# A change to a kernel

A Trainium2 kernel in Tile for eight cores. Each change is traced through the code before it is run; then its result is given, and at the end why.

## The inputs

From the reference program:

~~~python
kernel_name = 'mk_seq_postln_d1_jaxref_r8_c134c4'
~~~

The reference program's inputs, by name, type and shape, before any split over the cores:

~~~text
L0_attn_x: bfloat16 [4, 512, 256]
L0_attn_w_q: bfloat16 [256, 2048]
L0_attn_b_q: bfloat16 [2048]
L0_attn_w_down: bfloat16 [256, 64]
L0_attn_b_down: bfloat16 [64]
L0_attn_w_up: bfloat16 [64, 1024]
L0_attn_b_up: bfloat16 [1024]
L0_attn_w_o: bfloat16 [2048, 256]
L0_attn_b_o: bfloat16 [256]
L0_attn_qn_w: bfloat16 [128]
L0_attn_kn_w: bfloat16 [128]
L0_attn_gate_w: bfloat16 [16, 128, 128]
L0_attn_gate_b: bfloat16 [16, 128]
L0_ffn_w1: bfloat16 [1024, 256]
L0_ffn_b1: bfloat16 [1024]
L0_ffn_w2: bfloat16 [256, 1024]
L0_ffn_b2: bfloat16 [256]
~~~

## The kernel

This version passes the check below.

~~~python
import math
import numpy as np
import ml_dtypes
from concourse import bass, mybir
F32 = mybir.dt.float32
BF16 = mybir.dt.bfloat16
I32 = mybir.dt.int32
ACT = mybir.ActivationFunctionType
ALU = mybir.AluOpType
AX = mybir.AxisListType
H, KV, D, T, NQ, C = 16, 4, 128, 512, 256, 256
KCOL = [0, 256, 448, 576, 640]
QOFF = [0, 64, 128, 192]
def input_shard_spec():
    return {"L0_attn_x": (("core_a", "core_b"), None, None)}
def _bf(a):
    return np.ascontiguousarray(a).astype(ml_dtypes.bfloat16)
def _tables():
    pos = np.arange(T, dtype=np.float64)
    inv = 1.0 / 10000.0 ** (np.arange(0, D, 2, dtype=np.float64) / D)
    j = np.arange(D) // 2
    ang = inv[(2 * j) % 64][:, None] * pos[None, :]
    cos = np.cos(ang)
    sgn = np.where(np.arange(D) % 2 == 0, 1.0, -1.0)[:, None]
    sin = np.sin(ang) * sgn
    ktab = np.concatenate([cos, sin], 1)
    start = 2.0 ** (-2.0 ** (-(math.log2(H) - 3)))
    slopes = [start * start ** i for i in range(H)]
    i = np.arange(NQ)
    kk = np.arange(128)
    dist = 2 * i[None, :] - kk[:, None]
    alibi = np.stack([np.where(dist >= -1, np.exp(-s * np.maximum(dist, -1)), 0.0) for s in slopes], 1)
    par_tabs = []
    for par in range(2):
        q = 2 * i + par
        k = np.arange(T)
        caus = np.where(k[None, :] <= q[:, None], 0.0, -1e30)
        eye = (k[None, :] == q[:, None]).astype(np.float64)
        par_tabs.append(np.concatenate(
            [caus[:128, :256], caus[128:], eye[:128, :256], eye[128:],
             cos[:, par::2], sin[:, par::2]], 1))
    ptab = np.stack(par_tabs)
    swap = np.zeros((128, 128))
    swap[np.arange(128), np.arange(128) ^ 1] = 1.0
    msel = np.zeros((128, 128))
    mdup = np.zeros((128, 128))
    for p in range(128):
        msel[p if p < 64 else (p - 64) ^ 1, p] = 1.0
        mdup[p % 64, p] = 1.0
        mdup[64 + p % 64, p] = 1.0
    misc = np.concatenate([np.eye(128), swap, msel, mdup], 1)
    sw64 = np.arange(64) ^ 1
    ksel = np.concatenate([cos[:64], sin[sw64]], 0)
    qsel = np.stack([np.concatenate([cos[:64, par::2], sin[sw64][:, par::2]], 0) for par in range(2)])
    oneh = np.zeros((16, 16, 128))
    for a in range(16):
        oneh[a, a, :] = 1.0
    return ktab, alibi, ptab, misc, oneh, ksel, qsel
def kernel(tc, ins, outs):
    nc = tc.nc
    x = ins["L0_attn_x"]
    g = {k.replace("L0_attn_", "").replace("L0_ffn_", "f_"): v for k, v in ins.items()}
    out = outs[0]
    ktab_n, alibi_n, ptab_n, misc_n, oneh_n, ksel_n, qsel_n = _tables()
    ktab_d = nc.inline_tensor(_bf(ktab_n), name="c_ktab")
    alibi_d = nc.inline_tensor(_bf(alibi_n), name="c_alibi")
    ptab_d = nc.inline_tensor(_bf(ptab_n), name="c_ptab")
    misc_d = nc.inline_tensor(_bf(misc_n), name="c_misc")
    oneh_d = nc.inline_tensor(_bf(oneh_n), name="c_oneh")
    ksel_d = nc.inline_tensor(np.ascontiguousarray(ksel_n, dtype=np.float32), name="c_ksel")
    qsel_d = nc.inline_tensor(np.ascontiguousarray(qsel_n, dtype=np.float32), name="c_qsel")
    pid = nc.partition_id()
    par = pid % 2
    import contextlib
    es = contextlib.ExitStack()
    with es:
        cst = es.enter_context(tc.sbuf_pool(name="cst", bufs=1))
        wk = es.enter_context(tc.sbuf_pool(name="wk", bufs=2))
        pbig = es.enter_context(tc.psum_pool(name="pbig", bufs=2))
        psm = es.enter_context(tc.psum_pool(name="psm", bufs=3))
        def big(name):
            return pbig.tile([128, 4, 256], F32, name=name, tag="big")
        def sm(name, shape, dt=F32):
            return psm.tile(shape, dt, name=name, tag="sm")
        ones = cst.tile([128, 512], BF16, name="ones")
        nc.vector.memset(ones[:].bitcast(F32), float(np.array([0x3F803F80], np.uint32).view(np.float32)[0]))
        keep = psm.tile([128, 512], F32, name="sums", tag="keep", bufs=1)
        def warm(n, dst=None):
            for _ in range(n):
                nc.tensor.matmul(keep[:, 64:512] if dst is None else dst, ones[:, 0:128], ones[:, 0:448], start=True, stop=True)
        ET = mybir.EngineType
        with tc.manual_schedule(engines={ET.PE, ET.Activation, ET.Pool}):
            wqsel = cst.tile([128, 3, 128], BF16, name="wqsel")
            nc.vector.memset(wqsel[:, 2, :], 0.0)
            xt = cst.tile([128, 4, C], BF16, name="xt")
            nc.sync.dma_start(out=xt[:], in_=x[0].rearrange("(n p) c -> p n c", p=128))
            misc = cst.tile([128, 4, 128], BF16, name="misc")
            nc.scalar.dma_start(out=misc[:], in_=misc_d[:, :].rearrange("p (a b) -> p a b", a=4))
            xq = cst.tile([128, 2, C], BF16, name="xq")
            nc.gpsimd.dma_start(out=xq[:], in_=x[0].rearrange("(t p two) c -> two p t c", two=2, p=128)[bass.ds(par, 1)].squeeze(0))
            wdn = cst.tile([128, 2, 64], BF16, name="wdn")
            nc.sync.dma_start(out=wdn[:], in_=g["w_down"][:, :].rearrange("(n p) c -> p n c", p=128))
            bdn = cst.tile([64, 1], BF16, name="bdn")
            nc.scalar.dma_start(out=bdn[:], in_=g["b_down"][:].unsqueeze(1))
            wup = cst.tile([65, 1024], BF16, name="wup")
            nc.sync.dma_start(out=wup[0:64, :], in_=g["w_up"][:, :])
            nc.scalar.dma_start(out=wup[64:65, :], in_=g["b_up"][:].unsqueeze(0))
            nw = cst.tile([128, 2], BF16, name="nw")
            nc.gpsimd.dma_start(out=nw[:, 1:2], in_=g["kn_w"][:].unsqueeze(1))
            nc.gpsimd.dma_start(out=nw[:, 0:1], in_=g["qn_w"][:].unsqueeze(1))
            wq_r = g["w_q"][:, :].rearrange("(n p) c -> p n c", p=128)
            nc.sync.dma_start(out=wqsel[:, 0:2, 0:64], in_=wq_r[:, :, 0:64])
            nc.scalar.dma_start(out=wqsel[0:1, 2, 0:64], in_=g["b_q"][0:64].unsqueeze(0))
            nc.scalar.preload_act_table(ACT.Sqrt)
            kself = cst.tile([128, T], F32, name="kself")
            nc.sync.dma_start(out=kself[:], in_=ksel_d[:, :])
            qself = cst.tile([128, NQ], F32, name="qself", tag="qself")
            nc.gpsimd.dma_start(out=qself[:], in_=qsel_d[bass.ds(par, 1), :, :].squeeze(0))
            ptab = cst.tile([128, 2048], BF16, name="ptab")
            nc.gpsimd.dma_start(out=ptab[:, 0:768], in_=ptab_d[bass.ds(par, 1), :, 0:768].squeeze(0))
            wq = cst.tile([128, 2, 2048], BF16, name="wq", tag="wq")
            bq = cst.tile([128, 2048], BF16, name="bq", tag="bq")
            nc.vector.memset(bq[:].bitcast(F32), 0.0)
            nc.sync.dma_start(out=wq[:, :, 0:512], in_=wq_r[:, :, 0:512])
            nc.sync.dma_start(out=bq[0:1, :], in_=g["b_q"][:].unsqueeze(0))
            ktab = cst.tile([128, 2, T], BF16, name="ktab")
            nc.sync.dma_start(out=ktab[:], in_=ktab_d[:, :].rearrange("p (a b) -> p a b", a=2))
            for c4 in range(1, 4):
                nc.sync.dma_start(out=wq[:, :, c4 * 512:(c4 + 1) * 512], in_=wq_r[:, :, c4 * 512:(c4 + 1) * 512])
            nc.gpsimd.dma_start(out=ptab[:, 768:2048], in_=ptab_d[bass.ds(par, 1), :, 768:2048].squeeze(0))
            oneh = cst.tile([16, 16, 128], BF16, name="oneh")
            nc.sync.dma_start(out=oneh[:], in_=oneh_d[:, :, :])
            w1 = cst.tile([128, 8, C], BF16, name="w1")
            w2 = cst.tile([128, 2, 1024], BF16, name="w2")
            alibi = cst.tile([128, H, 256], BF16, name="alibi", tag="alibi")
            gw = cst.tile([128, H, D], BF16, name="gw")
            wo = cst.tile([128, H, C], BF16, name="wo")
            gbr = cst.tile([16, 128], BF16, name="gbr")
            rows = cst.tile([128, 1536], BF16, name="rows")
            def late_loads():
                nc.vector.memset(w1[0:1, 0, 0:1], 0.0)
                nc.sync.dma_start(out=w1[:], in_=g["f_w1"][:, :].rearrange("(n p) c -> p n c", p=128))
                nc.sync.dma_start(out=w2[:], in_=g["f_w2"][:, :].rearrange("(n p) c -> p n c", p=128))
                nc.sync.dma_start(out=alibi[:], in_=alibi_d[:, :, :])
                nc.sync.dma_start(out=gw[:], in_=g["gate_w"][:, :, :].rearrange("h d e -> d h e"))
                nc.sync.dma_start(out=gbr[:], in_=g["gate_b"][:, :])
                nc.sync.dma_start(out=wo[:], in_=g["w_o"][:, :].rearrange("(h p) c -> p h c", p=128))
                nc.sync.dma_start(out=rows[0:1, 0:1024], in_=g["f_b1"][:].unsqueeze(0))
                nc.sync.dma_start(out=rows[0:1, 1024:1280], in_=g["f_b2"][:].unsqueeze(0))
                nc.sync.dma_start(out=rows[0:1, 1280:1536], in_=g["b_o"][:].unsqueeze(0))
            ident = misc[:, 0, :]
            swap = misc[:, 1, :]
            cb = cst.tile([128, 4], F32, name="cb")
            nc.vector.memset(cb[:, 0:1], -30.0)
            nc.vector.memset(cb[:, 1:2], 1e-6)
            nc.vector.memset(cb[:, 2:3], 1e-5)
            neg30, eps6, eps5, junk = cb[:, 0:1], cb[:, 1:2], cb[:, 2:3], cb[:, 3:4]
            onesf = cst.tile([128, 128], F32, name="onesf")
            nc.vector.memset(onesf[:], 1.0)
            lat = cst.tile([65, T], BF16, name="lat")
            nc.vector.memset(lat[64:65, :], 1.0)
            v1 = cst.tile([128, 4, KV, 129], BF16, name="v1")
            nc.gpsimd.memset(v1[:, :, :, 128:129], 1.0)
            def touch(func, dep):
                nc.scalar.activation(junk, dep, func, scale=0.0)
            def swapped(dst, src):
                d = dst.rearrange("p (j two) -> p j two", two=2)
                v = src.rearrange("p (j two) -> p j two", two=2)
                nc.gpsimd.tensor_copy(out=d[:, :, 0], in_=v[:, :, 1])
                nc.gpsimd.tensor_copy(out=d[:, :, 1], in_=v[:, :, 0])
            wsel = cst.tile([65, 128], BF16, name="wsel")
            nc.gpsimd.tensor_copy(out=wsel[:, 0:64], in_=wup[:, 0:64])
            swapped(wsel[:, 64:128], wup[:, 0:64])
            mdupf = cst.tile([128, 128], F32, name="mdupf")
            nc.gpsimd.tensor_copy(out=mdupf[:], in_=misc[:, 3, :])
            for c in range(3):
                swapped(wqsel[:, c, 64:128], wqsel[:, c, 0:64])
            nc.gpsimd.memset(rows[:].bitcast(F32), 0.0)
            warm(8)
            xT = cst.tile([128, 2, T], BF16, name="xT")
            xTp = sm("xTp", [128, 2, T], BF16)
            for c in range(2):
                for n in range(4):
                    nc.tensor.transpose(xTp[:, c, n * 128:(n + 1) * 128], xt[:, n, c * 128:(c + 1) * 128], ident)
                nc.vector.tensor_copy(out=xT[:, c, :], in_=xTp[:, c, :])
            warm(2)
            lat_lo = cst.tile([64, T], BF16, name="lat_lo")
            latp = sm("latp", [64, T])
            for c in range(2):
                nc.tensor.matmul(latp[:], wdn[:, c, :], xT[:, c, :], start=(c == 0), stop=(c == 1))
            nc.vector.tensor_scalar(lat[0:64, :], latp[:], bdn[:], None, ALU.add)
            nc.vector.scalar_tensor_tensor(lat_lo[:], latp[:], bdn[:], lat[0:64, :], ALU.add, ALU.subtract)
            xqT = cst.tile([128, 2, NQ], BF16, name="xqT")
            xqTp = sm("xqTp", [128, 2, NQ], BF16)
            for n in range(2):
                for c in range(2):
                    nc.tensor.transpose(xqTp[:, c, n * 128:(n + 1) * 128], xq[:, n, c * 128:(c + 1) * 128], ident)
            nc.vector.tensor_copy(out=xqT[:], in_=xqTp[:])
            idf = cst.tile([128, 128], F32, name="idf")
            nc.vector.tensor_copy(out=idf[:], in_=ident)
            krr = cst.tile([128, KV, 2, T], BF16, name="krr")
            kw = cst.tile([128, 2, T], BF16, name="kw", tag="kw")
            ssk = cst.tile([128, 16], F32, name="ssk")
            rks = cst.tile([128, 16], F32, name="rks")
            rk = cst.tile([128, 16], F32, name="rk")
            ssq = keep[:, 0:32].rearrange("p (a b) -> p a b", a=2)
            sskp = keep[:, 32:48]
            nwsp = keep[:, 48:50]
            ksb = cst.tile([128, KV, T], BF16, name="ksb", tag="ksb")
            ksq = {}
            def k_sq(kv):
                q = wk.tile([128, T], BF16, name="sqk", bufs=4)
                if kv == 0:
                    nc.scalar.activation(q[:], kp01v[:, 0:512], ACT.Square)
                else:
                    nc.gpsimd.tensor_tensor(q[:], ksb[:, kv, :], ksb[:, kv, :], ALU.mult)
                ksq[kv] = q
            def k_sumsq(kv):
                for K in range(4):
                    nc.tensor.matmul(sskp[:, kv * 4 + K:kv * 4 + K + 1], ksq[kv][:, K * 128:(K + 1) * 128], ones[:, 0:1], start=True, stop=True)
            def k_norm(kvs):
                sl = slice(kvs[0] * 4, kvs[-1] * 4 + 4)
                nc.scalar.activation(ssk[:, sl], sskp[:, sl], ACT.Sqrt, bias=eps6, scale=1.0 / D)
                nc.vector.reciprocal(rk[:, sl], ssk[:, sl])
                nc.vector.tensor_scalar(rks[:, sl], rk[:, sl], 1.0 / (30.0 * math.sqrt(D)), None, ALU.mult)
            kb = {}
            def k_tab(kv):
                b1 = wk.tile([128, T], BF16, name="kb1", bufs=4)
                b2 = wk.tile([128, T], BF16, name="kb2", bufs=4)
                nc.gpsimd.tensor_tensor(b1[:], ksb[:, kv, :], kw[:, 0, :], ALU.mult)
                nc.gpsimd.tensor_tensor(b2[:], ksb[:, kv, :], kw[:, 1, :], ALU.mult)
                kb[kv] = (b1, b2)
            def k_rope(kv):
                b1, b2 = kb[kv]
                for j, (u, w) in enumerate([(b1, b2), (b2, b1)]):
                    r1 = sm("r1", [128, T])
                    nc.tensor.matmul(r1[:], ident, u[:], start=True, stop=False)
                    nc.tensor.matmul(r1[:], swap, w[:], start=False, stop=True)
                    if kv < 4:
                        nc.scalar.copy(krr[:, kv, j, :], r1[:])
                    else:
                        nc.vector.tensor_copy(out=krr[:, kv, j, :], in_=r1[:])
            qsa = cst.tile([128, 16, NQ], BF16, name="qsa", tag="qsa")
            qss = [qsa[:, 4 * i:4 * i + 4, :] for i in range(4)]
            qps, sqs = {}, {}
            def q_mm(kv):
                qp = big("qp")
                for h in range(4):
                    hc = slice((kv * 4 + h) * 128, (kv * 4 + h + 1) * 128)
                    for c in range(2):
                        nc.tensor.matmul(qp[:, h, :], wq[:, c, hc], xqT[:, c, :], start=(c == 0), stop=False)
                    nc.tensor.matmul(qp[:, h, :], bq[:, hc], ones[:, 0:256], start=False, stop=True)
                qps[kv] = qp
            def q_out(kv):
                nc.scalar.copy(qss[kv], qps[kv][:])
            def q_sq(kv):
                sq = wk.tile([128, 4, NQ], BF16, name="sq")
                nc.vector.tensor_tensor(sq[:], qss[kv], qss[kv], ALU.mult)
                sqs[kv] = sq
            def q_sumsq(kv):
                for h in range(4):
                    for t in range(2):
                        hh = kv * 4 + h
                        nc.tensor.matmul(ssq[:, t, hh:hh + 1], sqs[kv][:, h, t * 128:(t + 1) * 128], ones[:, 0:1], start=True, stop=True)
            rqTs = []
            def q_rms(half):
                sd = wk.tile([128, 2, 8], F32, name="sdq")
                nc.scalar.activation(sd[:], ssq[:, :, half * 8:half * 8 + 8], ACT.Sqrt, bias=eps6, scale=1.0 / D)
                rq = wk.tile([128, 2, 8], F32, name="rq")
                nc.vector.reciprocal(rq[:], sd[:])
                return rq
            def q_rT(rq):
                rqT = wk.tile([8, 256], BF16, name="rqT")
                rqTp = sm("rqTp", [8, 256])
                for t in range(2):
                    nc.tensor.transpose(rqTp[:, t * 128:(t + 1) * 128], rq[:, t, :], idf[:])
                nc.vector.tensor_copy(out=rqT[:], in_=rqTp[:])
                rqTs.append(rqT)
            def v_proj(K):
                vp = sm("vp", [128, 4, 128])
                nc.tensor.matmul(vp[:], lat[:, K * 128:(K + 1) * 128], wup[:, 512:1024], start=True, stop=True)
                nc.scalar.copy(v1[:, K, :, 0:128], vp[:])
            warm(1)
            kzp = sm("kzp", [128, T])
            nc.tensor.matmul(kzp[:], wsel[:], lat[:], start=True, stop=False)
            kp23 = big("kp23")
            kp23v = kp23[:].rearrange("p a b -> p (a b)")
            for kv in (2, 3):
                nc.tensor.matmul(kp23v[:, (kv - 2) * 512:(kv - 1) * 512], wup[:, kv * 128:(kv + 1) * 128], lat[:], start=True, stop=True)
            v_proj(0)
            nc.tensor.matmul(kzp[:], wsel[0:64, :], lat_lo[:], start=False, stop=True)
            kp01 = big("kp01")
            kp01v = kp01[:].rearrange("p a b -> p (a b)")
            nc.tensor.matmul(kp01v[:, 0:512], wup[:, 0:128], lat[:], start=True, stop=False)
            nc.tensor.matmul(kp01v[:, 0:512], wup[0:64, 0:128], lat_lo[:], start=False, stop=True)
            nc.tensor.matmul(kp01v[:, 512:1024], wup[:, 128:256], lat[:], start=True, stop=True)
            nc.tensor.matmul(nwsp, misc[:, 2, :], nw[:], start=True, stop=True)
            q0p = sm("q0p", [128, NQ])
            for c in range(2):
                nc.tensor.matmul(q0p[:], wqsel[:, c, :], xqT[:, c, :], start=(c == 0), stop=False)
            nc.tensor.matmul(q0p[:], wqsel[:, 2, :], ones[:, 0:256], start=False, stop=True)
            nc.scalar.copy(ksb[:, 2:4, :].rearrange("p a b -> p (a b)"), kp23v)
            v_proj(1)
            k_sq(0)
            nc.scalar.copy(ksb[:, 0:2, :].rearrange("p a b -> p (a b)"), kp01v)
            nws = cst.tile([128, 2], F32, name="nws")
            nc.vector.tensor_copy(out=nws[:], in_=nwsp)
            zq = cst.tile([128, NQ], F32, name="zq")
            nc.vector.scalar_tensor_tensor(zq[:], q0p[:], nws[:, 0:1], qself[:], ALU.mult, ALU.mult)
            kz = cst.tile([128, T], F32, name="kz")
            nc.vector.scalar_tensor_tensor(kz[:], kzp[:], nws[:, 1:2], kself[:], ALU.mult, ALU.mult)
            q_mm(0)
            k_sq(2)
            k_sq(3)
            k_sumsq(0)
            k_norm([0])
            qrp = sm("qrp", [128, NQ])
            nc.tensor.matmul(qrp[:], mdupf[:], zq[:], start=True, stop=True)
            rkd = wk.tile([128, 4, 128], F32, name="rkd", bufs=1)
            nc.vector.tensor_tensor(rkd[:], idf[:].unsqueeze(1).to_broadcast([128, 4, 128]), rk[:, 0:4].unsqueeze(2).to_broadcast([128, 4, 128]), ALU.mult)
            qrd = cst.tile([128, NQ], F32, name="qrd")
            nc.vector.tensor_copy(out=qrd[:], in_=qrp[:])
            nc.vector.tensor_scalar(kw[:], ktab[:], nw[:, 1:2], None, ALU.mult)
            late_loads()
            sel = []
            W = [256, 512]
            CO = [0, 256]
            rb0 = cst.tile([128, T], F32, name="rb0")
            def sel_rb():
                rb0p = sm("rb0p", [128, T])
                nc.tensor.matmul(rb0p[:], onesf[:], rkd[:].rearrange("p a b -> p (a b)"), start=True, stop=True)
                nc.scalar.copy(rb0[:], rb0p[:])
            def sel_scores():
                spb = big("spb")
                for t in range(2):
                    w = W[t]
                    sp = spb[:, 2 * t:2 * t + 2, :].rearrange("p a b -> p (a b)")[:, 0:w]
                    nc.tensor.matmul(sp, qrd[:, t * 128:(t + 1) * 128], kz[:, 0:w], start=True, stop=False)
                    nc.tensor.matmul(sp, ident, ptab[:, CO[t]:CO[t] + w], start=False, stop=True)
                for t in range(2):
                    w = W[t]
                    s = cst.tile([128, w], F32, name=f"s_{t}")
                    nc.vector.tensor_tensor(s[:], spb[:, 2 * t:2 * t + 2, :].rearrange("p a b -> p (a b)")[:, 0:w], rb0[:, 0:w], ALU.mult)
                    sel.append(s)
            work = [cst.tile([128, W[t]], F32, name=f"work_{t}") for t in range(2)]
            m8 = [cst.tile([128, 8], F32, name=f"m8_{t}") for t in range(2)]
            def topk_steps():
                for r in range(8):
                    for t in range(2):
                        nc.vector.max(m8[t][:], (sel[t] if r == 0 else work[t])[:])
                    yield
                    if r < 7:
                        for t in range(2):
                            nc.vector.match_replace(work[t][:], m8[t][:], (sel[t] if r == 0 else work[t])[:], -3e38)
                        yield
            tk = topk_steps()
            def topk(n):
                for _ in range(n):
                    next(tk, None)
            sab = cst.tile([128, 4], F32, name="sab")
            wthr = cst.tile([128, 2, 2], F32, name="wthr")
            def w_abs(wi, c):
                w = [w1, w2][wi]
                neg = wk.tile([128, 1024], BF16, name="wabs", bufs=1)
                nc.scalar.activation(neg[:], w[:].rearrange("p a b -> p (a b)")[:, c * 1024:(c + 1) * 1024], ACT.Abs, accum_out=sab[:, wi * 2 + c:wi * 2 + c + 1])
            q_out(0)
            q_sq(0)
            k_tab(0)
            k_sq(1)
            q_mm(1)
            q_out(1)
            q_sq(1)
            k_tab(1)
            k_tab(2)
            k_tab(3)
            q_mm(2)
            q_out(2)
            q_sq(2)
            q_sumsq(0)
            q_mm(3)
            q_sumsq(1)
            rq01 = q_rms(0)
            k_sumsq(2)
            k_sumsq(3)
            k_sumsq(1)
            k_norm([1, 2, 3])
            q_out(3)
            q_sq(3)
            qw = cst.tile([128, 2, NQ], BF16, name="qw")
            nc.vector.tensor_scalar(qw[:], ptab[:, 1536:2048].rearrange("p (a b) -> p a b", a=2), nw[:, 0:1], None, ALU.mult)
            q_rT(rq01)
            q_sumsq(2)
            sel_rb()
            v_proj(2)
            aa, es_, ths, rbs, qns = {}, {}, {}, {}, {}
            def q_bcast(kv):
                rbs[kv] = []
                for hp in range(2):
                    rbp = sm("rbp", [128, 2, NQ])
                    for h in range(2):
                        nc.tensor.matmul(rbp[:, h, :], oneh[0:8, kv % 2 * 4 + hp * 2 + h, :], rqTs[kv // 2][:], start=True, stop=True)
                    rbs[kv].append(rbp)
            def q_norm(kv):
                qn = wk.tile([128, 4, NQ], BF16, name="qn")
                for hp in range(2):
                    nc.vector.tensor_tensor(qn[:, hp * 2:hp * 2 + 2, :], rbs[kv][hp][:], qss[kv][:, hp * 2:hp * 2 + 2, :], ALU.mult)
                a1 = wk.tile([128, 4, NQ], BF16, name="a1", bufs=4)
                a2 = wk.tile([128, 4, NQ], BF16, name="a2", bufs=4)
                nc.vector.tensor_tensor(a1[:], qn[:], qw[:, 0:1, :].to_broadcast([128, 4, NQ]), ALU.mult)
                (nc.gpsimd if kv == 1 else nc.vector).tensor_tensor(a2[:], qn[:], qw[:, 1:2, :].to_broadcast([128, 4, NQ]), ALU.mult)
                aa[kv] = (a1, a2)
            def score(kv, part):
                a1, a2 = aa[kv]
                if part == 0 and kv not in es_:
                    es_[kv] = wk.tile([128, 4, 640], BF16, name="e", bufs=4)
                scp = big("scp")
                flat = scp[:].rearrange("p a b -> p (a b)")
                views = {}
                for K in [(0,), (1,), (2, 3)][part]:
                    n = 256 - 64 * K
                    if K < 2:
                        view = scp[:, :, 0:n]
                    else:
                        view = flat[:, (K - 2) * 512:(K - 2) * 512 + 4 * n].rearrange("p (h q) -> p h q", h=4)
                    for j, a in enumerate([a1, a2]):
                        hs = 2 if K < 2 else 4
                        for hp in range(0, 4, hs):
                            nc.tensor.matmul(view[:, hp:hp + hs, :], krr[:, kv, j, K * 128:(K + 1) * 128], a[:, hp:hp + hs, QOFF[K]:], start=(j == 0), stop=(j == 1))
                    views[K] = view
                for K, view in views.items():
                    nc.scalar.activation(es_[kv][:, :, KCOL[K]:KCOL[K + 1]], view, ACT.Tanh, scale=rks[:, kv * 4 + K:kv * 4 + K + 1])
            def expo(kv):
                e = es_[kv]
                for c0, c1 in [(0, 256), (256, 640)]:
                    nc.scalar.activation(e[:, :, c0:c1], e[:, :, c0:c1], ACT.Exp, bias=neg30, scale=30.0)
            def weigh(kv, eng=None):
                e = es_[kv]
                for K in range(4):
                    n = 256 - 64 * K
                    (nc.gpsimd if eng is None or (eng == "split" and K == 0) else nc.vector).tensor_tensor(e[:, :, KCOL[K]:KCOL[K + 1]], e[:, :, KCOL[K]:KCOL[K + 1]], alibi[:, kv * 4:kv * 4 + 4, 0:n], ALU.mult)
            maskT = cst.tile([128, 640], BF16, name="maskT")
            mb = maskT[:].unsqueeze(1).to_broadcast([128, 4, 640])
            terns = {}
            def w_thr():
                sabp = sm("sabp", [128, 2])
                for c in range(2):
                    nc.tensor.matmul(sabp[:], onesf[:], sab[:].rearrange("p (w c) -> p c w", w=2)[:, c, :], start=(c == 0), stop=(c == 1))
                for j, sgn in enumerate([1.0, -1.0]):
                    nc.vector.tensor_scalar(wthr[:, j, :], sabp[:], sgn * 0.5 / (1024 * 256), sgn * 0.5e-8, ALU.mult, [ALU.max, ALU.min][j])
            def w_tern(wi, step):
                wf = [w1, w2][wi][:].rearrange("p a b -> p (a b)")
                if step == 0:
                    terns[wi] = wk.tile([128, 2048], BF16, name="wneg", bufs=2)
                    nc.vector.tensor_scalar(terns[wi][:], wf, wthr[:, 1, wi:wi + 1], None, ALU.is_lt)
                else:
                    nc.vector.tensor_scalar(wf, wf, wthr[:, 0, wi:wi + 1], None, ALU.is_gt)
                    nc.gpsimd.tensor_tensor(wf, wf, terns[wi][:], ALU.subtract)
                    terns[wi] = wf
            def w_trans(wi, half):
                tern = terns[wi]
                tp = sm("wtp", [128, 1024], BF16)
                for b in range(8):
                    if wi == 0:
                        blk = tern[:, b * 256 + half * 128:b * 256 + half * 128 + 128]
                    else:
                        fb = half * 4 + b // 2
                        eh = b % 2
                        blk = tern[:, eh * 1024 + fb * 128:eh * 1024 + fb * 128 + 128]
                    nc.tensor.transpose(tp[:, b * 128:(b + 1) * 128], blk, ident)
                return tp
            def w_copy(wi, half, tp):
                if wi == 1:
                    nc.vector.tensor_copy(out=wT[wi][:, half * 1024:(half + 1) * 1024], in_=tp[:])
                else:
                    nc.scalar.copy(wT[wi][:, half * 1024:(half + 1) * 1024], tp[:])
            def mask():
                mTp = sm("mTp", [128, 768], BF16)
                mq = []
                for t in range(2):
                    thr = cst.tile([128, 1], F32, name=f"thr_{t}")
                    nc.vector.tensor_scalar(thr[:], m8[t][:, 7:8], -1e20, None, ALU.max)
                    mq.append(thr)
                for t in range(2):
                    m = cst.tile([128, W[t]], BF16, name=f"mq_{t}")
                    nc.vector.scalar_tensor_tensor(m[:], sel[t][:], mq[t][:], ptab[:, 768 + CO[t]:768 + CO[t] + W[t]], ALU.is_ge, ALU.max)
                    mq[t] = m
                for mcol, (t, K) in enumerate([(0, 0), (1, 0), (0, 1), (1, 1), (1, 2), (1, 3)]):
                    nc.tensor.transpose(mTp[:, mcol * 128:(mcol + 1) * 128], mq[t][:, K * 128:(K + 1) * 128], ident)
                nc.vector.tensor_copy(out=maskT[:, 0:256], in_=mTp[:, 0:256])
                nc.vector.tensor_copy(out=maskT[:, 256:576], in_=mTp[:, 320:640])
                nc.vector.tensor_copy(out=maskT[:, 576:640], in_=mTp[:, 704:768])
            yrs, yns, yTs, gps, gts, ygs, dens = {}, {}, {}, {}, {}, {}, {}
            rdA = cst.tile([128, KV, 8], F32, name="rdA")
            den = {}
            def a_mask(kv, eng=None):
                (eng or nc.vector).tensor_tensor(es_[kv][:], es_[kv][:], mb, ALU.mult)
            def a_av(kv):
                p = es_[kv]
                yp = big("yp")
                ya = yp[:].rearrange("p (t a) b -> p t (a b)", t=2)[:, :, 0:387].rearrange("p t (h d) -> p t h d", h=3)
                yb = sm("yb", [128, 2, 129])
                for half in range(2):
                    for t in range(2):
                        for h in range(4):
                            for K in [range(1 + 2 * t), [1 + 2 * t]][half]:
                                q0 = max(QOFF[K], t * 128)
                                c0 = KCOL[K] + q0 - QOFF[K]
                                m = t * 128 + 128 - q0
                                dst = ya[128 - m:, t, h, :] if h < 3 else yb[128 - m:, t, :]
                                nc.tensor.matmul(dst, p[:, h, c0:c0 + m], v1[:, K, kv, :], start=(K == 0 and (h == 0 or (h == 3 and t == 0))), stop=(half == 1), skip_group_check=True)
                yrs[kv] = (ya, yb[:])
            def a_norm(kv):
                ya, yb = yrs[kv]
                rd = rdA[:, kv, :].rearrange("p (t h) -> p t h", t=2)
                nc.vector.reciprocal(rd[:, :, 0:3], ya[:, :, :, 128])
                nc.vector.reciprocal(rd[:, :, 3], yb[:, :, 128])
                yn = wk.tile([128, 2, 4, 128], BF16, name="yn")
                nc.vector.tensor_tensor(yn[:, :, 0:3, :], ya[:, :, :, 0:128], rd[:, :, 0:3].unsqueeze(3).to_broadcast([128, 2, 3, 128]), ALU.mult)
                nc.vector.tensor_tensor(yn[:, :, 3, :], yb[:, :, 0:128], rd[:, :, 3:4].to_broadcast([128, 2, 128]), ALU.mult)
                yns[kv] = yn
            def a_tr(kv):
                yTp = sm("yTp", [128, 4, 256], BF16)
                for t in range(2):
                    for h in range(4):
                        nc.tensor.transpose(yTp[:, h, t * 128:(t + 1) * 128], yns[kv][:, t, h, :], ident)
                yT = wk.tile([128, 4, 256], BF16, name="yT", bufs=4)
                if kv > 0:
                    nc.vector.tensor_copy(out=yT[:], in_=yTp[:])
                else:
                    nc.scalar.copy(yT[:], yTp[:])
                yTs[kv] = yT
            def a_gate(kv, fill=0):
                gp = big("gp")
                gt = wk.tile([128, 4, 256], BF16, name="gt", tag="sq")
                for _ in range(fill):
                    nc.tensor.matmul(gp[:, 0:2, :], ones[:, 0:128], ones[:], start=True, stop=True)
                for h in range(4):
                    nc.tensor.matmul(gp[:, h, :], gw[:, kv * 4 + h, :], yTs[kv][:, h, :], start=True, stop=True)
                for h in range(4):
                    hh = kv * 4 + h
                    nc.scalar.activation(gt[:, h, :], gp[:, h, :], ACT.Sigmoid, bias=gbT[:, hh:hh + 1])
                gts[kv] = gt
            def a_yg(kv):
                yg = wk.tile([128, 4, 256], BF16, name="yg")
                nc.vector.tensor_tensor(yg[:], gts[kv][:], yTs[kv][:], ALU.mult)
                ygs[kv] = yg
            def a_out(kv, ts=(0, 1)):
                for t in ts:
                    for h in range(4):
                        nc.tensor.matmul(oacc[:, t, :], ygs[kv][:, h, t * 128:(t + 1) * 128], wo[:, kv * 4 + h, :],
                                         start=False, stop=(kv == 3 and h == 3), skip_group_check=True)
            q_bcast(0)
            q_norm(0)
            k_rope(0)
            q_sumsq(3)
            rq23 = q_rms(1)
            touch(ACT.Exp, ssk[:, 15:16])
            sel_scores()
            v_proj(3)
            score(0, 0)
            q_bcast(1)
            q_norm(1)
            score(0, 1)
            k_rope(1)
            score(0, 2)
            q_rT(rq23)
            expo(0)
            weigh(0)
            score(1, 0)
            q_bcast(2)
            q_norm(2)
            score(1, 1)
            k_rope(2)
            score(1, 2)
            expo(1)
            weigh(1)
            score(2, 0)
            q_bcast(3)
            q_norm(3)
            gbT = cst.tile([128, 16], F32, name="gbT")
            gbp = sm("gbp", [128, 16], BF16)
            nc.tensor.transpose(gbp[:], gbr[:], ident[0:16, 0:16])
            nc.vector.tensor_copy(out=gbT[:], in_=gbp[:])
            score(2, 1)
            k_rope(3)
            score(2, 2)
            expo(2)
            weigh(2)
            score(3, 0)
            warm(5)
            score(3, 1)
            warm(9)
            w_abs(0, 0)
            score(3, 2)
            warm(3)
            expo(3)
            topk(20)
            mask()
            touch(ACT.Sigmoid, es_[3][:, 3, 639:640])
            warm(5)
            oacc = psm.tile([128, 2, 256], F32, name="oacc", tag="keep", bufs=1)
            for t in range(2):
                nc.tensor.matmul(oacc[:, t, :], ident, xq[:, t, :], start=(t == 0), stop=False, skip_group_check=True)
                nc.tensor.matmul(oacc[:, t, :], ones[:, 0:128], rows[:, 1280:1536], start=False, stop=False, skip_group_check=True)
            wTa = cst.tile([128, 2, 2048], BF16, name="wTa", tag="qsa")
            wT = [wTa[:, 0, :], wTa[:, 1, :]]
            w1T = wT[0].rearrange("p (c f) -> p c f", c=2)
            w2T = wT[1].rearrange("p (f e) -> p f e", f=8)
        with tc.manual_schedule(engines={ET.PE, ET.Activation, ET.Pool, ET.DVE}):
            a_mask(0)
            a_av(0)
            a_mask(1)
            a_mask(2)
            w_abs(0, 1)
            w_abs(1, 0)
            w_abs(1, 1)
            weigh(3)
            a_av(1)
            a_norm(0)
            a_norm(1)
            a_mask(3, nc.gpsimd)
            a_tr(0)
            a_av(2)
            a_norm(2)
            a_gate(0)
            a_tr(1)
            w_thr()
            w_tern(0, 0)
            a_tr(2)
            a_gate(1)
            w_tern(0, 1)
            a_av(3)
            a_yg(0)
            a_gate(2)
            a_norm(3)
            a_out(0)
            a_yg(1)
            a_tr(3)
            a_out(1, (0,))
            a_gate(3)
            a_out(1, (1,))
            a_yg(2)
            w_tern(1, 0)
            w_tern(1, 1)
            okc = cst.tile([128, 1], F32, name="okc")
            okb = cst.tile([128, KV, 8], F32, name="okb")
            nc.vector.tensor_scalar(okb[:], rdA[:], 1e30, None, ALU.is_le)
            nc.vector.tensor_reduce(okc[:], okb[:].rearrange("p a b -> p (a b)"), AX.X, ALU.add)
            a_out(2)
            touch(ACT.Sqrt, gts[3][:, 3, 255:256])
            w_copy(0, 0, w_trans(0, 0))
            a_yg(3)
            okp = sm("okp", [1, 1])
            nc.tensor.matmul(okp[:], okc[:], onesf[:, 0:1], start=True, stop=True)
            oki = cst.tile([1, 1], I32, name="oki")
            nc.vector.tensor_copy(out=oki[:], in_=okp[:])
            a_out(3)
            w_copy(0, 1, w_trans(0, 1))
            mine = cst.tile([128, 512], BF16, name="mine")
            def finish():
                def ln_stats(srcs, nm, eps):
                    mv = wk.tile([128, 2, 2], F32, name=nm + "_mv")
                    for t in range(2):
                        st = wk.tile([128, 6], F32, name=nm + "_st")
                        nc.vector.bn_stats(st[:], srcs[t])
                        nc.vector.bn_aggr(mv[:, t, :], st[:])
                    sd = wk.tile([128, 2, 2], F32, name=nm + "_sd")
                    nc.scalar.activation(sd[:, 0, :], mv[:, :, 1], ACT.Sqrt, bias=eps)
                    nc.vector.reciprocal(sd[:, 1, :], sd[:, 0, :])
                    return mv, sd
                hps = []
                for half in range(2):
                    hp = big("hp")
                    hps.append(hp)
                    for f4 in range(4):
                        f = half * 4 + f4
                        nc.tensor.matmul(hp[:, f4, :], rows[:, f * 128:(f + 1) * 128], ones[:, 0:256], start=(f4 % 2 == 0), stop=False, skip_group_check=True)
                x1 = cst.tile([128, 2, 256], F32, name="x1")
                x1T = cst.tile([128, 2, 256], BF16, name="x1T")
                mv, sd = ln_stats([oacc[:, 0, :], oacc[:, 1, :]], "ln1", eps5)
                touch(ACT.Gelu, sd[:, 0, 0:1])
                wtps = [w_trans(1, half) for half in range(2)]
                x1Tp = sm("x1Tp", [128, 2, 256])
                for t in range(2):
                    nc.vector.tensor_scalar(x1[:, t, :], oacc[:, t, :], mv[:, t, 0:1], sd[:, 1, t:t + 1], ALU.subtract, ALU.mult)
                    for c in range(2):
                        nc.tensor.transpose(x1Tp[:, c, t * 128:(t + 1) * 128], x1[:, t, c * 128:(c + 1) * 128], idf[:])
                nc.vector.tensor_copy(out=x1T[:], in_=x1Tp[:])
                for half in range(2):
                    w_copy(1, half, wtps[half])
                hT = cst.tile([128, 8, 256], BF16, name="hT", tag="bq")
                for half in range(2):
                    hp = hps[half]
                    for f4 in range(4):
                        f = half * 4 + f4
                        for c in range(2):
                            nc.tensor.matmul(hp[:, f4, :], w1T[:, c, f * 128:(f + 1) * 128], x1T[:, c, :], start=False, stop=(c == 1), skip_group_check=True)
                    nc.scalar.activation(hT[:, half * 4:half * 4 + 4, :], hp[:], ACT.Gelu)
                touch(ACT.Sqrt, hT[:, 7, 255:256])
                ops = []
                for t in range(2):
                    ops.append(sm("op", [128, 256]))
                    nc.tensor.matmul(ops[t][:], ones[:, 0:128], rows[:, 1024:1280], start=True, stop=False)
                    nc.tensor.matmul(ops[t][:], idf[:], x1[:, t, :], start=False, stop=False)
                for f0 in (0, 4):
                    for t in range(2):
                        for f in range(f0, f0 + 4):
                            nc.tensor.matmul(ops[t][:], hT[:, f, t * 128:(t + 1) * 128], w2T[:, f, :], start=False, stop=(f == 7))
                for t in range(2):
                    st = wk.tile([128, 6], F32, name="ln2_st")
                    mv = wk.tile([128, 2], F32, name="ln2_mv")
                    sd = wk.tile([128, 2], F32, name="ln2_sd")
                    nc.vector.bn_stats(st[:], ops[t][:])
                    nc.vector.bn_aggr(mv[:], st[:])
                    nc.scalar.activation(sd[:, 0:1], mv[:, 1:2], ACT.Sqrt, bias=eps5)
                    nc.vector.reciprocal(sd[:, 1:2], sd[:, 0:1])
                    nc.vector.tensor_scalar(mine[:, t * 256:(t + 1) * 256], ops[t][:], mv[:, 0:1], sd[:, 1:2], ALU.subtract, ALU.mult)
            safe = nc.values_load(oki[0:1, 0:1], engines=[ET.PE, ET.Activation, ET.DVE, ET.Pool], min_val=0, max_val=4096)
        with tc.If(safe == 4096, preferred_fallthrough_block=True) as cmp:
            with tc.manual_schedule(engines={ET.PE, ET.Activation, ET.Pool, ET.DVE}):
                finish()
        with cmp.Else():
            start = 2.0 ** (-2.0 ** (-(math.log2(H) - 3)))
            dist = cst.tile([128, NQ], F32, name="dist", tag="qself")
            nc.gpsimd.iota(dist[:], pattern=[[2, NQ]], base=0, channel_multiplier=-1, allow_small_or_imprecise_dtypes=True)
            nc.vector.tensor_scalar(dist[:], dist[:], -1.0, None, ALU.max)
            pen = cst.tile([128, 640], BF16, name="pen", tag="kw")
            nc.vector.tensor_scalar(pen[:], maskT[:], -1.0, 1e30, ALU.add, ALU.mult)
            uu = cst.tile([128, 1024], F32, name="uu", tag="ksb")
            u, rmax = uu[:, 0:640], uu[:, 640:896]
            ur = cst.tile([128, 640], F32, name="ur")
            for t in range(2):
                nc.tensor.matmul(oacc[:, t, :], ident, xq[:, t, :], start=(t == 0), stop=False, skip_group_check=True)
                nc.tensor.matmul(oacc[:, t, :], ones[:, 0:128], rows[:, 1280:1536], start=False, stop=False, skip_group_check=True)
            for kv in range(KV):
                for part in range(3):
                    score(kv, part)
                e = es_[kv]
                for h in range(4):
                    slope = start * start ** (kv * 4 + h)
                    for K in range(4):
                        ks = slice(KCOL[K], KCOL[K + 1])
                        nc.vector.scalar_tensor_tensor(u[:, ks], dist[:, 0:256 - 64 * K], -slope / 30.0, e[:, h, ks], ALU.mult, ALU.add)
                    nc.vector.tensor_tensor(u[:], u[:], pen[:], ALU.add)
                    nc.gpsimd.partition_all_reduce(ur[:], u[:], 128, bass.bass_isa.ReduceOp.max)
                    nc.vector.tensor_copy(out=rmax[:], in_=ur[:, 0:NQ])
                    for K in range(1, 4):
                        nc.vector.tensor_tensor(rmax[:, QOFF[K]:], rmax[:, QOFF[K]:], ur[:, KCOL[K]:KCOL[K + 1]], ALU.max)
                    for K in range(4):
                        ks = slice(KCOL[K], KCOL[K + 1])
                        nc.vector.tensor_tensor(u[:, ks], e[:, h, ks], rmax[:, QOFF[K]:], ALU.subtract)
                    nc.scalar.activation(e[:, h, :], u[:], ACT.Exp, scale=30.0)
                weigh(kv, nc.vector)
                a_mask(kv)
                a_av(kv)
                a_norm(kv)
                a_tr(kv)
                a_gate(kv)
                a_yg(kv)
                a_out(kv)
            touch(ACT.Sqrt, gts[3][:, 3, 255:256])
            finish()
        every = [cst.tile([128, 8, 256], BF16, name=f"every{t}", tag=["wq", "alibi"][t]) for t in range(2)]
        ov = out[:, :, :].rearrange("b (t p two) c -> t p b (two c)", two=2, p=128)
        with tc.collective(replica_groups=[list(range(8))], shared_outs=[every[0][:], every[1][:]], sems=2) as cc:
            for t in range(2):
                cc.remote_dma_broadcast_einops(every[t][:], mine[:, t * 256:(t + 1) * 256], remote_sem=cc.sems[t], repeat="R p c -> S p R c")
            for t in range(2):
                cc.wait_inc(cc.sems[t], 16, acquire=[every[t][:]])
                (nc.sync if t == 0 else nc.scalar).dma_start(out=ov[t], in_=every[t][:].rearrange("p (b two) c -> p b (two c)", two=2))
~~~

## The check

Each version is built for the chip and then run in the instruction-level simulator with its race detector on. The run must end, and the outputs must be finite and agree with the reference within bounds. A version can fail by a data race, a semaphore race, a deadlock, NaN or inf, wrong values, a read of memory that it has not written, or a refusal by the build. The simulator fills memory that was never written with NaN and refuses most reads of bytes that still belong to an earlier tile. Tile gives a tile its slot at its first write; tiles of one tag take their slots in the order in which the code first writes them, while other ready work may be reordered; a deadlock over slots is found when the kernel is built.

## Change 1, to the kernel above

~~~diff
--- before.py
+++ after.py
@@ -549,6 +549,12 @@
                     for h in range(4):
                         nc.tensor.matmul(oacc[:, t, :], ygs[kv][:, h, t * 128:(t + 1) * 128], wo[:, kv * 4 + h, :],
                                          start=False, stop=(kv == 3 and h == 3), skip_group_check=True)
+            def hp_bias(half):
+                hp = big("hp")
+                for f4 in range(4):
+                    f = half * 4 + f4
+                    nc.tensor.matmul(hp[:, f4, :], rows[:, f * 128:(f + 1) * 128], ones[:, 0:256], start=(f4 % 2 == 0), stop=False, skip_group_check=True)
+                return hp
             q_bcast(0)
             q_norm(0)
             k_rope(0)
@@ -639,16 +645,16 @@
             a_out(1, (0,))
             a_gate(3)
             a_out(1, (1,))
-            a_yg(2)
             w_tern(1, 0)
             w_tern(1, 1)
+            a_yg(2)
             okc = cst.tile([128, 1], F32, name="okc")
             okb = cst.tile([128, KV, 8], F32, name="okb")
             nc.vector.tensor_scalar(okb[:], rdA[:], 1e30, None, ALU.is_le)
             nc.vector.tensor_reduce(okc[:], okb[:].rearrange("p a b -> p (a b)"), AX.X, ALU.add)
+            w_copy(0, 0, w_trans(0, 0))
             a_out(2)
             touch(ACT.Sqrt, gts[3][:, 3, 255:256])
-            w_copy(0, 0, w_trans(0, 0))
             a_yg(3)
             okp = sm("okp", [1, 1])
             nc.tensor.matmul(okp[:], okc[:], onesf[:, 0:1], start=True, stop=True)
@@ -658,6 +664,7 @@
             w_copy(0, 1, w_trans(0, 1))
             mine = cst.tile([128, 512], BF16, name="mine")
             def finish():
+                hps = [hp_bias(0), hp_bias(1)]
                 def ln_stats(srcs, nm, eps):
                     mv = wk.tile([128, 2, 2], F32, name=nm + "_mv")
                     for t in range(2):
@@ -668,13 +675,6 @@
                     nc.scalar.activation(sd[:, 0, :], mv[:, :, 1], ACT.Sqrt, bias=eps)
                     nc.vector.reciprocal(sd[:, 1, :], sd[:, 0, :])
                     return mv, sd
-                hps = []
-                for half in range(2):
-                    hp = big("hp")
-                    hps.append(hp)
-                    for f4 in range(4):
-                        f = half * 4 + f4
-                        nc.tensor.matmul(hp[:, f4, :], rows[:, f * 128:(f + 1) * 128], ones[:, 0:256], start=(f4 % 2 == 0), stop=False, skip_group_check=True)
                 x1 = cst.tile([128, 2, 256], F32, name="x1")
                 x1T = cst.tile([128, 2, 256], BF16, name="x1T")
                 mv, sd = ln_stats([oacc[:, 0, :], oacc[:, 1, :]], "ln1", eps5)
@@ -688,6 +688,9 @@
                 nc.vector.tensor_copy(out=x1T[:], in_=x1Tp[:])
                 for half in range(2):
                     w_copy(1, half, wtps[half])
+                x1h = cst.tile([128, 2, 2, 256], BF16, name="x1h")
+                nc.vector.tensor_copy(out=x1h[:, 0], in_=x1[:])
+                nc.vector.tensor_tensor(x1h[:, 1], x1[:], x1h[:, 0], ALU.subtract)
                 hT = cst.tile([128, 8, 256], BF16, name="hT", tag="bq")
                 for half in range(2):
                     hp = hps[half]
@@ -701,11 +704,13 @@
                 for t in range(2):
                     ops.append(sm("op", [128, 256]))
                     nc.tensor.matmul(ops[t][:], ones[:, 0:128], rows[:, 1024:1280], start=True, stop=False)
-                    nc.tensor.matmul(ops[t][:], idf[:], x1[:, t, :], start=False, stop=False)
+                    for j in range(2):
+                        nc.tensor.matmul(ops[t][:], ident, x1h[:, j, t, :], start=False, stop=False)
                 for f0 in (0, 4):
                     for t in range(2):
                         for f in range(f0, f0 + 4):
                             nc.tensor.matmul(ops[t][:], hT[:, f, t * 128:(t + 1) * 128], w2T[:, f, :], start=False, stop=(f == 7))
+                mvs = []
                 for t in range(2):
                     st = wk.tile([128, 6], F32, name="ln2_st")
                     mv = wk.tile([128, 2], F32, name="ln2_mv")
@@ -713,6 +718,8 @@
                     nc.vector.bn_stats(st[:], ops[t][:])
                     nc.vector.bn_aggr(mv[:], st[:])
                     nc.scalar.activation(sd[:, 0:1], mv[:, 1:2], ACT.Sqrt, bias=eps5)
+                    mvs.append((mv, sd))
+                for t, (mv, sd) in enumerate(mvs):
                     nc.vector.reciprocal(sd[:, 1:2], sd[:, 0:1])
                     nc.vector.tensor_scalar(mine[:, t * 256:(t + 1) * 256], ops[t][:], mv[:, 0:1], sd[:, 1:2], ALU.subtract, ALU.mult)
             safe = nc.values_load(oki[0:1, 0:1], engines=[ET.PE, ET.Activation, ET.DVE, ET.Pool], min_val=0, max_val=4096)
~~~

### Trace

1. The diff, hunk by hunk.
 - `hp_bias(half)` is a new helper: a `big` PSUM tile, four bias matmuls from `rows` and `ones`.
 - `a_yg(2)` moves behind `w_tern(1, 0)` and `w_tern(1, 1)` (DVE order; tag `yg`, 2 slots).
 - `w_copy(0, 0, w_trans(0, 0))` moves ahead of `a_out(2)` and the Sqrt touch (PE and ACT order; one `sm` bank, `wT[0]`).
 - `finish` takes `hps = [hp_bias(0), hp_bias(1)]`; the inline loop goes.
 - New `x1h`, [128,2,2,256] BF16 in `cst`, written twice by DVE.
 - The fp32 identity matmul of `x1` becomes two bf16 matmuls with `ident`.
 - The second layer norm is split into two loops through `mvs` (tags `ln2_mv`, `ln2_sd`, 2 slots each).

2. `hp_bias`. Each `hp` is [128,4,256] F32, 4096 bytes, so two banks. f4 = 0 and 1 share bank 0, f4 = 2 and 3 share bank 1. `start=(f4 % 2 == 0)` clears the bank at f4 = 0 and 2; f4 = 1 and 3 find clear bits and overwrite, as the Trainium skill states in "PSUM — Partial Sum Buffer". The later `start=False` matmuls therefore accumulate. For half = 1, f runs from 4 to 7 and the rows slice ends at column 1024, inside `f_b1`. The old loop stood after the `ln_stats` definition, which emits nothing, so the emitted order is the same. Both `hp` tiles take the two `big` slots of gp(2) and gp(3), whose readers are the sigmoids of `a_gate(2)` and `a_gate(3)`, already queued on ACT. Closed.

3. `a_yg(2)` later. Could DVE block behind `w_tern(1, *)` on something that needs yg(2)?
 - `w_tern(1, 0)` reads `w2` and `wthr`, both produced by earlier instructions, and writes the second `wneg` slot.
 - `w_tern(1, 1)` overwrites `w2` on DVE; Pool then subtracts. Neither reads a yg.
 - yg(2) takes the slot of yg(0), whose reader is `a_out(0)`, earlier on PE and dependent on nothing moved.
 - gt(2) and yT(2) stay held: gt(3) took gt(1)'s slot, freed by `a_yg(1)`, and yT has four slots.
 - yg(3) takes yg(1)'s slot, freed by `a_out(1, (1,))`, which precedes the moved transposes.
 No cycle.

4. `w_trans(0, 0)` earlier. PE is now: `a_out(1,(1,))`, eight transposes, `a_out(2)`, okp, `a_out(3)`. The transposes need `w1` after Pool's subtract in `w_tern(0, 1)`, which was written long before and needs only the first `wneg` and the DVE compare. They also need an `sm` slot. First writes in order are sabp, yTp(2), yb(3), yTp(3), wtp, okp, wtp. With three slots, wtp takes yTp(2)'s (read by its DVE copy), okp takes yb(3)'s (read by `a_norm(3)`), and the second wtp takes yTp(3)'s. All those readers precede on DVE, and the order of first writes is the old one.

5. On ACT, `w_copy(0, 0)` now stands behind `a_gate(3)`'s sigmoids and ahead of the Sqrt touch. It waits for the transposes only. `wTa` takes qsa's slot, whose last readers are `q_norm(3)`'s DVE multiplies, long done. The copy function sits in every table set according to "ScalarE: Activation LUTs", so the move across the table switch does no harm. The transposes' bank is not oacc's bank, so oacc's open accumulation bits are not cleared.

6. `x1h`, contents. `x1h[:, 0]` is [128,2,256] and matches `x1[:]`. The second instruction reads F32 `x1` and BF16 `x1h[:, 0]`, both in SBUF at partition 0, so the quadrant hazard does not arise, and it writes the remainder. Both halves are written before the matmul reads `x1h[:, j, t, :]` for j, t in {0,1}. `ident` is BF16, as is the moving operand, N = 256, one bank. The high and low parts together keep about 16 bits of x1, so the residual is far tighter than the surrounding bf16 data. Is the bf16 subtract an accumulation that a builder check might refuse? It is an elementwise op with no reduction; the `lat_lo` remainder has the same form. Values and legality close.

7. `op` slots. `sm` order in `finish`: wtp(1,0), wtp(1,1), x1Tp, op0, op1. In the If arm op0 waits for the DVE copy of x1Tp, op1 for the `w_copy(1, 0)` one. Both stand on DVE before the x1h casts and need nothing from `op`. The first matmul has `start=True`, the rest `start=False`, and `stop` falls at f = 7. Each op has its own bank.

8. Layer norm split. t = 0 and t = 1 now both hold `mv` and `sd` at once: two allocations, two slots per tag. A third comes only with the Else call of `finish`, and each pair's readers finish within its own branch. DVE runs stats0, aggr0, stats1, aggr1, recip0, scale0, recip1, scale1; ACT runs sqrt0, sqrt1. sqrt1 needs aggr1, ahead of recip0, so there is no cycle. The loop unpacks the matching `(mv, sd)` and `ops[t]`.

9. Space. x1h adds 2048 bytes per partition; it has its own tag in `cst`, and the second call reuses the slot as x1 does. Summing `cst` with 32-byte padding and shared tags counted once:
 - through `rows`: 65856
 - through `krr`: 85120
 - through `qsa`: 99648
 - through `work_1`: 111968
 - through `gbT`: 116192
 - ok tiles, `mine`, `x1`, `x1T`: 120480
 - `ur`: 123040
 - with x1h: 125088

10. `wk`: sqk, kb1, kb2 and sq 16384; sdq and rq 256; rqT 1024; rkd 2048; wabs 2048; qn 4096; a1 and a2 16384; e 20480; wneg 8192; yn 4096; yT 8192; yg 4096. That is 87296, and the six layer-norm tags at 64 each give 384 more, so 87680. The total is 212768. "SBUF — State Buffer" gives 224 KiB less 16 KiB of descriptor scratch, about 208 KiB or 212992 bytes. At most about 224 bytes remain. The printed tiles fit, but any reservation the printed lines do not show, such as builder constants, could consume the margin. The verdict cannot rest on such a reservation.

11. Else branch. It calls `a_yg` and `a_out` in its own order and then `finish`, whose new pieces use only closures defined before it. `w1` and `w2` are already ternary and `misc` is never reallocated, so `ident` is valid there.

12. Weighing. No ordering, slot or value fault was found. The riskiest new access is x1h's read by PE, closed by the two DVE writes ahead of it. The remaining exposure is the SBUF total, which fits by at most some 224 bytes; a build refusal for space is the leading alternative. The forecast is a pass, with that reserve.

Verdict before the run: it passes the check (chance of passing: 75 in 100).

### Result

The version passed the check.

## Why change 1 passed

A near version deadlocked:

~~~text
concourse.bass_interp.DeadlockException: Deadlock detected!
Tile scp_1187 (needed by I-1188, InstMatmult from kernel.py::428) is waiting for a slot of tag 'big' of pool 'pbig' (bufs=2); all of that tag's slots are held by hp_1018, hp_1048.
If the tiles on a line above must be live at the same time, raise bufs= for their tag or give some of them another tag.
Core 0, ins I-1189, InstMatmult from kernel.py::428 deadlocked waiting for instruction I-1188, InstMatmult from kernel.py::428 to start in instruction I-1189
Core 0, ins I-1190, InstMatmult from kernel.py::428 deadlocked waiting for instruction I-1188, InstMatmult from kernel.py::428 to start in instruction I-1190
[cut]
~~~

From that version to this one:

~~~diff
--- before.py
+++ after.py
@@ -655,5 +655,4 @@
             w_copy(0, 0, w_trans(0, 0))
             a_out(2)
-            hps = [hp_bias(0)]
             touch(ACT.Sqrt, gts[3][:, 3, 255:256])
             a_yg(3)
@@ -664,7 +663,7 @@
             a_out(3)
             w_copy(0, 1, w_trans(0, 1))
-            hps.append(hp_bias(1))
             mine = cst.tile([128, 512], BF16, name="mine")
-            def finish(hps):
+            def finish():
+                hps = [hp_bias(0), hp_bias(1)]
                 def ln_stats(srcs, nm, eps):
                     mv = wk.tile([128, 2, 2], F32, name=nm + "_mv")
@@ -727,5 +726,5 @@
         with tc.If(safe == 4096, preferred_fallthrough_block=True) as cmp:
             with tc.manual_schedule(engines={ET.PE, ET.Activation, ET.Pool, ET.DVE}):
-                finish(hps)
+                finish()
         with cmp.Else():
             start = 2.0 ** (-2.0 ** (-(math.log2(H) - 3)))
@@ -768,5 +767,5 @@
                 a_out(kv)
             touch(ACT.Sqrt, gts[3][:, 3, 255:256])
-            finish([hp_bias(0), hp_bias(1)])
+            finish()
         every = [cst.tile([128, 8, 256], BF16, name=f"every{t}", tag=["wq", "alibi"][t]) for t in range(2)]
         ov = out[:, :, :].rearrange("b (t p two) c -> t p b (two c)", two=2, p=128)
~~~

The easiest place to break is the `big` tag, two slots, across the two arms. The loop over `kv` in the Else arm opens with `score(kv, part)`, whose `scp = big("scp")` must get a slot before the rest of that loop can proceed. `hps = [hp_bias(0), hp_bias(1)]` as the first line of `finish` keeps this right: in the Else arm it runs after the last `a_gate`, and in the If arm nothing else asks for `big` afterwards.

The near version wrote both bias tiles before the If, and only `finish(hps)` in the If arm read them; Else built its own pair. The message says `scp_1187`, needed by I-1188, waits for tag 'big' while `hp_1018` and `hp_1048` hold all slots. These are the two hoisted tiles and the first `scp` of Else: every other `score` call stands before them in the code, and Else's own pair is written after its last `score`. The pair stays held there.

The deciding rule comes from the message and the code: tiles of one tag that are live together need a slot each, and here the pair plus `scp` need three of two. By the check's text, a deadlock over slots is found when the kernel is built.

On a chip. No chip run of this version is shown, and a pass in the simulator leaves that open.

The trace in hindsight. The forecast was right, but the deciding check is only half done. Step 2 settles the If arm. Its words "Both `hp` tiles take the two `big` slots of gp(2) and gp(3)" fail in Else: there the last two `big` tiles are `yp` and `gp` of kv = 3, read by `a_norm(3)` and the sigmoids. Step 11 says `finish` is called last there but never counts `big` slots against `scp`.

The other recounts hold: the `sm` order in steps 4 and 7, 125088 and 87680 bytes in steps 9 and 10, total 212768, 224 below 212992. The pass settles step 10's doubt about an unseen reservation: the build found room.

To carry over. When a PSUM tile is first written before or inside an If whose other arm uses the same tag, count that tag's live tiles along each arm, including an arm that never reads the tile.
